# A change to a kernel

A Trainium2 kernel in raw Bass. Each change is traced through the code before it is run; then its result is given, and at the end why.

## The inputs

The reference program's inputs, by name, type and shape:

~~~text
r_item_emb_d128: float32 [2048, 128]
r_item_id: int32 [2048]
r_likes_level: int32 [2048]
r_views_level: int32 [2048]
r_item_seq: int32 [2048, 50]
L0_rec_item_table: float32 [91718, 128]
L0_rec_cate_table: float32 [11, 128]
L0_rec_mm_w: float32 [128, 128]
L0_rec_mm_b: float32 [128]
L0_rec_mm_ln_g: float32 [128]
L0_rec_mm_ln_b: float32 [128]
L0_rec_aw1: float32 [512, 64]
L0_rec_ab1: float32 [64]
L0_rec_aw2: float32 [64, 1]
L0_rec_ab2: float32 [1]
L0_rec_se_w1: float32 [5, 2]
L0_rec_se_b1: float32 [2]
L0_rec_se_w2: float32 [2, 5]
L0_rec_se_b2: float32 [5]
L0_rec_bil_W: float32 [4, 128, 128]
L0_rec_cross_K: float32 [2, 1920, 1920]
L0_rec_cross_bias: float32 [2, 1920]
L0_rec_w1: float32 [1920, 512]
L0_rec_b1: float32 [512]
L0_rec_ln1g: float32 [512]
L0_rec_ln1b: float32 [512]
L0_rec_w2: float32 [512, 256]
L0_rec_b2: float32 [256]
L0_rec_ln2g: float32 [256]
L0_rec_ln2b: float32 [256]
L0_rec_w3: float32 [256, 1]
L0_rec_b3: float32 [1]
~~~

## The kernel

This version passes the check below. Parts that the changes do not touch are left out, as marked.

~~~python
from contextlib import ExitStack
import concourse.bass as bass
from concourse import mybir
ALU = mybir.AluOpType
ACT = mybir.ActivationFunctionType
AX = mybir.AxisListType
F32 = mybir.dt.float32
F32R = mybir.dt.float32r
I32 = mybir.dt.int32
P = 128
EMB = 128
SEQ = 50
HID = 64
FIELDS = 5
FEATS = FIELDS + FIELDS * (FIELDS - 1) // 2
TILES = (4, 4, 4, 4)
# ... lines 17 to 20 left out
GRP = 10
SUB = 5
NG = SEQ // GRP
# ... lines 24 to 30 left out
SBUFS = 3
BANKS = 3
# ... lines 33 to 35 left out
DMA = 16
# ... lines 37 to 47 left out
for _name, _n in (("g1", 4), ("lb1", 4), ("g2", 2), ("lb2", 2), ("w3", 2 * TPC * TPC), ("cb", 2 * FEATS), ("ab1t", 1), ("aw2h", 2)):
# ... lines 49 to 51 left out
BLOCKS = 2 * FEATS * UNITS
STREAM = BLOCKS + FEATS
STEPS = 2 * FEATS
EARLY = 2
EXTRA = FEATS * UNITS
LEAD = 3
OPEN_TILES = 3
OPEN_STEPS = LEAD + NG * OPEN_TILES
EARLY_AT = OPEN_STEPS
# ... lines 61 to 69 stand in the diff
class Step:
# ... lines 71 to 81 stand in the diff
    plan[-1].last = True
    for k in range(FEATS):
        plan.append(Step(0, k, (0, EARLY), k * UNITS))
        plan[-1].early = True
    for c in range(CHUNKS):
# ... lines 87 to 92 stand in the diff
    where = group_steps()
# ... lines 94 to 112 stand in the diff
def link(eng, sem, ins):
    ins.then_inc(sem, 1)
    eng.wait_ge(sem, 1).then_inc(sem, -1)
def build(nc, idx_d, table_d, cate_d, embT_d, rows_d, cols_d, mmw_d, aw1_d, bil_d, kx_d, w1_d, w2_d, out_d, ntiles):
    assert sum(TILES) == ntiles
    with ExitStack() as ctx:
# ... lines 119 to 122 left out
        def sem(name):
            return ctx.enter_context(nc.semaphore(name))
        dnn_d = nc.dram_tensor("dnn_scratch", (ntiles, P, FEATS, P), F32, kind="Internal").ap()
        img_d = nc.dram_tensor("img_scratch", (ntiles, P, EMB), F32, kind="Internal").ap()
        xps = ps("xps", [P, BANKS + 1, 512])
        FCB = BANKS
# ... lines 129 to 135 stand in the diff
        spare = xps[:, 0:2, :].rearrange("p k n -> p (k n)")
        tps2 = spare[:, 0:SUB * P]
        gps2 = spare[:, SUB * P:(SUB + 1) * P]
        hscore2 = xps[:, 2, 0:GRP]
        x_at = -(-nc.sbuf_base // 32) * 32
        x1f = sb("x1f", [P, TPC, FEATS, P])
        x0f = sb("x0f", [P, TPC, FEATS, P])
        assert nc.sbuf_base == x_at + 8 * TPC * FEATS * P
        X1l = nc.alloc_sbuf_tensor_at("X1l", [P, TPC, FEATS, P], F32R, offset=x_at)
        X0l = nc.alloc_sbuf_tensor_at("X0l", [P, TPC, FEATS, P], F32R, offset=x_at + 4 * TPC * FEATS * P)
        X0h = sb("X0h", [P, TPC, FEATS, P], F32R)
        X1h = sb("X1h", [P, TPC, FEATS, P], F32R)
# ... lines 148 to 153 left out
        eT = sb("eT", [P, 2, SUB * P])
# ... lines 155 to 158 left out
        tT = sb("tT", [P, 2, P])
# ... lines 160 to 169 left out
        cb = tiny[:, 0:2]
# ... lines 171 to 183 left out
        tgt = sb("tgt", [P, EMB])
# ... lines 185 to 199 left out
        ident = sb("ident", [P, P])
# ... lines 201 to 216 left out
        def col(name, k, n=1):
            a, _ = COLS[name]
            return cols[:, a + k:a + k + n]
# ... lines 220 to 232 left out
        img_landed = [sem(f"img_landed{i}") for i in range(SBUFS)]
        act_done = sem("act_done")
# ... lines 235 to 242 left out
        x_ready = sem("x_ready")
        x0_free = sem("x0_free")
        bank_free = sem("bank_free")
# ... lines 246 to 250 left out
        feat_landed = [sem(f"feat_landed{i}") for i in range(SBUFS)]
        e_landed = [sem(f"e_landed{i}") for i in range(NG)]
        S_free = sem("S_free")
        tp_ready = sem("tp_ready")
        tp_free = sem("tp_free")
        tp2_ready = sem("tp2_ready")
        tp2_free = sem("tp2_free")
        eT_ready = sem("eT_ready")
        eT_free = sem("eT_free")
# ... lines 260 to 263 left out
        weighed = sem("weighed")
        e_free = sem("e_free")
        sum_done = sem("sum_done")
# ... lines 267 to 272 stand in the diff
        m_ready = sem("m_ready")
        fvar_ready = sem("fvar_ready")
        fsd_ready = sem("fsd_ready")
        tgt_ready = sem("tgt_ready")
        tT_ready = sem("tT_ready")
# ... lines 278 to 292 left out
        plan = make_plan()
        opening, early = plan[:EARLY_AT], plan[EARLY_AT:CHUNK_AT]
# ... lines 295 to 306 left out
        def by_tile(x, tiles):
            return x.rearrange("p (t b) -> p t b", b=P)[:, tiles[0]:tiles[1], :]
        def some(x, p):
            return x[:, p.tiles[0]:p.tiles[1], p.n, :]
        def fresh(p):
            return some((x1f, x0f)[p.layer], p)
        def e_sub(g, u, s):
            return e[:, g * GRP + 2 * s + u, :]
        block = ctx.enter_context(nc.Block())
        @block.sync
        def _(sp):
            sp.dma_start(idx_all[:], idx_d).then_inc(idx_in, DMA)
            sp.dma_start(dn[:].rearrange("p f b -> p (f b)"), embT_d).then_inc(img_in, DMA)
            sp.dma_start(mmw, mmw_d).then_inc(img_in, DMA)
            sp.dma_start(img_rows.rearrange("p q n -> p (q n)"), rows_d[:, 0:IMG_ROWS]).then_inc(img_in, DMA)
            sp.dma_start(rows[:], rows_d[:, IMG_ROWS:NROWS]).then_inc(consts_in, DMA)
            sp.dma_start(cols[:], cols_d).then_inc(consts_in, DMA)
            sp.dma_start(aw1, aw1_d.rearrange("(q p) n -> p q n", p=P)).then_inc(consts_in, DMA)
            sp.dma_start(bil[:], bil_d.rearrange("i d e -> d i e")).then_inc(late_in, DMA)
            sp.dma_start(w2[:], w2_d.rearrange("(k p) n -> p k n", p=P)).then_inc(late_in, DMA)
            for w in range(TOTAL):
# ... lines 328 to 331 left out
                sp.dma_start(raw[:, raw_slot(w), 0:width(w)], src).then_inc(raw_landed[raw_slot(w)], DMA)
            sp.wait_ge(out_stored, CHUNKS * DMA)
        @block.gpsimd
        def _(pool):
            nc.gpsimd.memset(ident[:], 0.0).then_inc(ident_z, 1)
# ... lines 337 to 339 left out
            pool.wait_ge(idx_in, DMA)
            def gather(dst, table, t, s, landed):
# ... lines 342 to 344 left out
                ).then_inc(landed, DMA)
# ... lines 346 to 352 left out
            for t in range(ntiles):
                for g in range(NG):
# ... lines 355 to 358 left out
                    for s in range(g * GRP, (g + 1) * GRP):
                        gather(e[:, s, :], table_d, t, s, e_landed[g])
                        if (s + 1) % (GRP if t < OPEN_TILES else SUB) == 0:
                            pool.wait_ge(e_landed[g], (t * GRP + s + 1 - g * GRP) * DMA)
        @block.tensor
        def _(pe):
            mm = nc.tensor.matmul
            def images():
                pe.wait_ge(img_in, 3 * DMA)
# ... lines 368 to 379 stand in the diff
                for s in range(SUB):
                    last = nc.tensor.transpose(tps2[:, s * P:(s + 1) * P], e_sub(g, 1, s), ident[:])
                if swing:
# ... lines 383 to 388 stand in the diff
                nc.tensor.transpose(gps, tgt[:], ident[:]).then_inc(tp_ready, 1)
            def hidden(shared=True):
                pe.wait_ge(te_ready, 1).then_inc(te_ready, -1)
                for a, b in ((0, 512), (512, SUB * P)):
                    if a and shared:
                        pe.wait_ge(hscore_free, 1).then_inc(hscore_free, -1)
                    for u in range(2):
                        last = mm(hsum[u * HID:(u + 1) * HID, a:b], A12[:], eT[:, u, a:b], start=True, stop=False)
                    if b == SUB * P:
                        last.then_inc(eT_free, 2)
                    for u in range(2):
                        last = mm(hsum[u * HID:(u + 1) * HID, a:b], A3[:], teT[:, u, a:b], start=False, stop=True)
                last.then_inc(h_ready, 1)
            def score(to=hscore):
                pe.wait_ge(hid_ready, 1).then_inc(hid_ready, -1)
                for s in range(SUB):
                    last = mm(to[:, 2 * s:2 * s + 2], hidT[:, s * P:(s + 1) * P], col("aw2h", 0, 2), start=True, stop=True)
                last.then_inc(score_ready, 1)
            def head_share(t):
                par = t % 2
                pe.wait_ge(tT_ready, 1).then_inc(tT_ready, -1)
                pe.wait_ge(bank4_free, 1).then_inc(bank4_free, -1)
                mm(mps[:, P:2 * P], A02[:], tT[:, par, :], start=True, stop=True)
                mm(mps[:, 2 * P:2 * P + 1], tT[:, par, :], avec[:], start=True, stop=True).then_inc(m_ready, 1)
# ... lines 413 to 418 left out
            def tail_turn(t):
                pe.wait_ge(se_ready, 1).then_inc(se_ready, -1)
                pe.wait_ge(tp_free, 1).then_inc(tp_free, -1)
                for f in range(FIELDS):
                    last = nc.tensor.transpose(tps[:, f * P:(f + 1) * P], S[:, t % SBUFS, f, :], ident[:])
                last.then_inc(tp_ready, 1)
            def tail_bilinear():
                pe.wait_ge(seT_ready, 1).then_inc(seT_ready, -1)
                pe.wait_ge(bank4_free, 1).then_inc(bank4_free, -1)
                for i in range(4):
                    last = mm(mps[:, i * P:(i + 1) * P], bil[:, i, :], dn[:, i, :], start=True, stop=True)
                last.then_inc(m_ready, 1)
# ... lines 431 to 438 stand in the diff
                pe.wait_ge(w_ready, 1).then_inc(w_ready, -1)
                for i in range(KG):
                    k = kg * KG + i
                    if p.n == 0:
                        pe.wait_ge(x_ready, 1).then_inc(x_ready, -1)
# ... lines 444 to 446 left out
                    m2 = mm(out, wl, Xh[:, a:b, k, :], start=False, stop=(k == FEATS - 1))
                    if i == 0:
                        m0.then_inc(split_free, 1)
                        if p.chunk and p.k == 0 and kg == 0:
# ... lines 451 to 455 left out
            def w1_products(c):
                T = TILES[c]
                assert T > 1
                tiles = [b for b in (0, 1, 3, 2) if b < T]
                whole = FEATS - LOOK if c == CHUNKS - 1 else FEATS
                order = [(k, b) for k in range(whole) for b in tiles] + [(k, b) for b in range(T) for k in range(whole, FEATS)]
                for k, b in order:
                    if b == 0:
                        pe.wait_ge(w_ready, 1).then_inc(w_ready, -1)
                        pe.wait_ge(x_ready, 1).then_inc(x_ready, -1)
                    if k == 0 and b < BANKS:
                        pe.wait_ge(bank_free, 1).then_inc(bank_free, -1)
# ... lines 468 to 486 left out
                for b in range(T, BANKS):
                    pe.wait_ge(bank_free, 1).then_inc(bank_free, -1)
# ... lines 489 to 511 left out
            def fc_w3(T):
                pe.wait_ge(bank4_free, 1).then_inc(bank4_free, -1)
                for js in pairs(T):
                    pe.wait_ge(g_ready, 1).then_inc(g_ready, -1)
                    for j in js:
                        for k in range(H2 // P):
                            last = mm(mps[0:T, 0:P], col("w3", (k * TPC + j) * TPC, T), g2T([j], k)[:, 0, :],
                                      start=(j == 0 and k == 0), stop=(j == T - 1 and k == H2 // P - 1))
                last.then_inc(logits_ready, 1)
            def opening_step(p):
                if p.summed:
                    pe.wait_ge(hscore_free, 1).then_inc(hscore_free, -1)
                    score(hscore2)
                if p.open:
                    hidden(shared=p.last)
                if p.pair is not None:
                    tail_bilinear()
                if p.lift is not None:
# ... lines 530 to 542 stand in the diff
                T, k = p.fc, p.k
                products(p, 0)
                if T and 2 <= k < T + 2:
                    fc_turn1(k - 2)
                if p.open:
                    hidden()
                if p.pair is not None:
                    tail_bilinear()
                if p.grp:
# ... lines 552 to 558 stand in the diff
                    fc_turn2(pairs(T)[0])
                if T > 2 and k == T + 4:
                    fc_turn2(pairs(T)[1])
                if T and k == T + 5:
                    fc_w3(T)
                products(p, 2)
                if T and 2 <= k < T + 2:
# ... lines 566 to 572 stand in the diff
            images()
            pe.wait_ge(ident_ok, 1)
            pe.wait_ge(consts_ok, 1)
            for p in opening:
                if p.lift == 0:
# ... lines 578 to 587 stand in the diff
                if j < T:
                    fc_turn1(j, j)
                if j:
                    fc_w2(j - 1, j - 1)
            for q, js in enumerate(pairs(T)):
# ... lines 593 to 595 left out
        def _(act):
            af = nc.scalar.activation
            def done(ins):
                link(act, act_done, ins)
            def images():
                act.wait_ge(img_var, 1).then_inc(img_var, -1)
                af(img_sd, img_mv[:, :, 1], ACT.Sqrt, bias=eps[:]).then_inc(img_sd_ready, 1)
                act.wait_ge(img_norm, 1).then_inc(img_norm, -1)
                flat = dn[:].rearrange("p t n -> p (t n)")
                af(flat, flat, ACT.Gelu).then_inc(img_gelu, 1)
                act.wait_ge(img_gelu, 1).then_inc(img_gelu, -1)
                act.dma_start(img_d.rearrange("t p n -> p t n"), dn[:]).then_inc(img_stored, DMA)
                act.wait_ge(img_stored, DMA)
# ... lines 609 to 620 stand in the diff
                if swing is not None:
                    af(tT[:, swing % 2, :], gps2, ACT.Copy).then_inc(tT_ready, 1)
                done(af(eT[:, 1, :], tps2, ACT.Copy))
                act.sem_inc(tp2_free, 1)
                act.sem_inc(eT_ready, 1)
            def copy_tT(t):
                act.wait_ge(tp_ready, 1).then_inc(tp_ready, -1)
                done(af(tT[:, t % 2, :], gps, ACT.Copy))
                act.sem_inc(tp_free, 1)
                act.sem_inc(tT_ready, 1)
            def exps(g):
                act.wait_ge(sc_ready, 1).then_inc(sc_ready, -1)
                if g:
                    af(corr[:, g:g + 1], nmax[:, g - 1:g], ACT.Exp, scale=-1.0, bias=nmax[:, g:g + 1])
                done(af(pw[:], sc[:, g, :], ACT.Exp, bias=nmax[:, g:g + 1], accum_out=gsum[:, g:g + 1]))
                act.sem_inc(p_ready, 1)
            def weigh(g):
                for s in range(GRP):
                    x = e[:, g * GRP + s, :]
                    last = af(x, x, ACT.Copy, scale=pw[:, s:s + 1])
                last.then_inc(weighed, 1)
            def tail_gate():
                act.wait_ge(gate_ready, 1).then_inc(gate_ready, -1)
                af(g5[:], g5[:], ACT.Exp, scale=-1.0).then_inc(gexp_ready, 1)
            def tail_copy(t, opened=False):
                if 0 < t <= TILES[0]:
                    act.wait_ge(dn_free, 1).then_inc(dn_free, -1)
                elif t:
                    act.wait_ge(dnn_stored, DMA * (t - TILES[0]))
# ... lines 650 to 653 left out
                else:
                    act.wait_ge(tp_ready, 1).then_inc(tp_ready, -1)
                    done(af(dn[:, 0:FIELDS, :].rearrange("p s b -> p (s b)"), tps, ACT.Copy))
                    act.sem_inc(tp_free, 1)
                act.sem_inc(S_free, 1)
                act.sem_inc(seT_ready, 1)
            def tail_store(t):
                act.wait_ge(dn_full, 1).then_inc(dn_full, -1)
                act.dma_start(dnn_d[t], dn[:, 0:FEATS, :]).then_inc(dnn_stored, DMA)
            def tail_hi(j):
                act.wait_ge(dn_full, 1).then_inc(dn_full, -1)
                af(X0h[:, j, :, :], dn[:, 0:FEATS, :], ACT.Copy).then_inc(hi_done, 1)
            def w_hi(w):
                rs, n = raw_slot(w), width(w)
                act.wait_ge(raw_landed[rs], DMA).then_inc(raw_landed[rs], -DMA)
                if w >= LOOK:
                    act.wait_ge(split_free, 1).then_inc(split_free, -1)
                af(Wh[:, split_slot(w), 0:n], raw[:, rs, 0:n], ACT.Copy).then_inc(hi_done, 1)
            def rows_load(c):
                act.wait_ge(x1_free, 1).then_inc(x1_free, -1)
                act.wait_ge(dnn_stored, DMA * (BASE[c] + TILES[c] - TILES[0]))
                for i, (a, b) in enumerate(LOADS):
                    act.dma_start(x1f[:, 0:TILES[c], a:b, :],
                                  dnn_d[BASE[c]:BASE[c] + TILES[c], :, a:b, :].rearrange("t p f b -> p t f b")).then_inc(rows_landed[i], DMA)
            def r_hi(c, k):
                for i, (a, _) in enumerate(LOADS):
                    if k == a:
                        act.wait_ge(rows_landed[i], c * DMA)
                act.wait_ge(x0_free, 1).then_inc(x0_free, -1)
                T = TILES[c]
                af(X0h[:, 0:T, k, :], x1f[:, 0:T, k, :], ACT.Copy).then_inc(hi_done, 1)
            def x_hi(p):
                act.wait_ge(xnew_ready, 1).then_inc(xnew_ready, -1)
                af(some((X1h, X0h)[p.layer], p), fresh(p), ACT.Copy).then_inc(xhi_done, 1)
            def fc_sd(T):
                act.wait_ge(fvar_ready, 1).then_inc(fvar_ready, -1)
                af(fsd[:, 0:T], fmv[:, 0:T, 1], ACT.Sqrt, bias=eps[:]).then_inc(fsd_ready, 1)
# ... lines 691 to 708 left out
            def fc_exp(c):
                T = TILES[c]
                act.wait_ge(logits_ready, 1).then_inc(logits_ready, -1)
                if c:
                    act.wait_ge(out_stored, c * DMA)
# ... lines 714 to 716 left out
            def fc_out(c):
                act.wait_ge(probs_ready, 1).then_inc(probs_ready, -1)
                act.dma_start(out_d[BASE[c]:BASE[c] + TILES[c], :], probs[0:TILES[c], :]).then_inc(out_stored, DMA)
            def load_table(func):
                done(af(warm, eps[:], func))
            def unit(w):
                if w + LOOK < TOTAL:
                    w_hi(w + LOOK)
            def opening_step(p):
                if p.fetch is not None:
                    head_fetch(p.fetch)
                if p.lift is not None:
                    tail_copy(p.lift, opened=True)
# ... lines 730 to 736 stand in the diff
                    copy_tT(p.swing)
                if p.gate is not None:
                    tail_gate()
                if p.summed:
                    exps(p.summed[1])
# ... lines 742 to 747 stand in the diff
                    r_hi(c, FEATS - 1)
                if T and k == T + 6:
                    fc_exp(c - 1)
                if T and k == T + 7:
                    fc_out(c - 1)
                if p.pair is not None:
                    tail_copy(p.pair)
                unit(p.first)
                if p.fetch is not None:
                    head_fetch(p.fetch)
                if p.summed:
                    exps(p.summed[1])
                    weigh(p.summed[1])
                if p.prev:
                    x_hi(p.prev)
                if p.gate is not None:
                    tail_gate()
                if p.grp:
                    copy_eT(0)
                unit(p.first + 1)
# ... lines 768 to 774 stand in the diff
                    fc_gelu2(pairs(T)[0])
# ... lines 776 to 785 stand in the diff
                for k in range(FEATS):
                    unit(EXTRA + c * STREAM + BLOCKS + k)
                    if k == 0:
                        x_hi(chunks[c][-1])
# ... lines 790 to 794 left out
            act.sem_inc(S_free, SBUFS)
            act.sem_inc(tp_free, 1)
            act.sem_inc(tp2_free, 1)
            act.sem_inc(eT_free, 2)
            act.wait_ge(consts_ok, 1).then_inc(consts_ok, -1)
            images()
            for p in opening:
                opening_step(p)
                if p.k == 6:
# ... lines 804 to 813 stand in the diff
            fc_sd(T)
            load_table(ACT.Gelu)
            for j in range(T):
# ... lines 817 to 820 left out
            for q, js in enumerate(pairs(T)):
# ... lines 822 to 826 left out
        def _(dve):
# ... lines 828 to 850 left out
            def head_aim(t):
                par, b = t % 2, t % SBUFS
                dve.wait_ge(img_landed[b], (t // SBUFS + 1) * DMA)
                dve.wait_ge(feat_landed[b], (t // SBUFS + 1) * (3 * DMA))
                done(v.tensor_tensor(tgt[:], S[:, b, 2, :], S[:, b, 3, :], ALU.add))
                dve.sem_inc(tgt_ready, 1)
                done(v.tensor_scalar(keep[:, par, :], idx_all[:, t, 0:SEQ], 0.0, None, ALU.not_equal))
                done(v.tensor_scalar(mbias[:, par, :], idx_all[:, t, 0:SEQ], 0.0, MASKED, ALU.is_equal, ALU.mult))
            def head_neg(t):
                par = t % 2
                dve.wait_ge(m_ready, 1).then_inc(m_ready, -1)
                done(v.tensor_scalar(negT[:, par, :], mps[:, P:2 * P], col("ab1t", 0), -1.0, ALU.add, ALU.mult))
                done(v.tensor_scalar(cb[:, par:par + 1], mps[:, 2 * P:2 * P + 1], aconst[:], None, ALU.add))
                dve.sem_inc(bank4_free, 1)
            def times_target(t):
                par = t % 2
                dve.wait_ge(eT_ready, 2).then_inc(eT_ready, -2)
                v.tensor_tensor(teT[:].rearrange("p u (s b) -> p (u s) b", b=P), eT[:].rearrange("p u (s b) -> p (u s) b", b=P),
                                tT[:, par:par + 1, :].to_broadcast([P, GRP, P]), ALU.mult).then_inc(te_ready, 1)
            def hidden_max(t):
                par = t % 2
                dve.wait_ge(h_ready, 1).then_inc(h_ready, -1)
                v.tensor_tensor(hidT[:].rearrange("p (s b) -> p s b", s=SUB), hsum.rearrange("p (s b) -> p s b", s=SUB),
                                negT[:, par:par + 1, :].to_broadcast([P, SUB, P]), ALU.max).then_inc(hid_ready, 1)
            def softmax_max(t, g, scores=hscore):
                par = t % 2
                k = slice(g * GRP, (g + 1) * GRP)
                dve.wait_ge(score_ready, 1).then_inc(score_ready, -1)
                done(v.scalar_tensor_tensor(out=sc[:, g, :], in0=scores, scalar=cb[:, par:par + 1], in1=keep[:, par, k],
                                            op0=ALU.add, op1=ALU.mult))
                dve.sem_inc(hscore_free, 1)
                done(v.tensor_tensor(sc[:, g, :], sc[:, g, :], mbias[:, par, k], ALU.add))
                done(v.tensor_reduce(gmax[:], sc[:, g, :], AX.X, ALU.max))
                before = nmax[:, g - 1:g] if g else -LEAST
                v.tensor_scalar(nmax[:, g:g + 1], gmax[:], -1.0, before, ALU.mult, ALU.min).then_inc(sc_ready, 1)
# ... lines 886 to 894 left out
            def history(t, g):
                par = t % 2
                softmax_sum(g)
                dve.wait_ge(weighed, 1).then_inc(weighed, -1)
                x = e[:, g * GRP:(g + 1) * GRP, :].rearrange("p s d -> p d s")
                done(v.tensor_reduce(hist[:] if g else acc[:, par, :], x, AX.X, ALU.add))
                dve.sem_inc(e_free, 1)
                if g:
                    done(v.scalar_tensor_tensor(out=acc[:, par, :], in0=acc[:, par, :], scalar=corr[:, g:g + 1],
                                                in1=hist[:], op0=ALU.mult, op1=ALU.add))
            def tail_fold(t):
# ... lines 906 to 921 left out
            def tail_gate_apply(t):
                b = t % SBUFS
                dve.wait_ge(gexp_ready, 1).then_inc(gexp_ready, -1)
                done(v.tensor_scalar(g5[:], g5[:], 1.0, None, ALU.add))
                done(v.reciprocal(g5[:], g5[:]))
                done(v.tensor_tensor(S[:, b, :, :], S[:, b, :, :],
                                     g5[:].rearrange("p (f o) -> p f o", o=1).to_broadcast([P, FIELDS, EMB]), ALU.mult))
                dve.sem_inc(se_ready, 1)
            def tail_pairs():
                dve.wait_ge(m_ready, 1).then_inc(m_ready, -1)
                at = FIELDS
                for i in range(4):
                    n = FIELDS - 1 - i
                    v.tensor_tensor(dn[:, at:at + n, :], dn[:, i + 1:FIELDS, :],
                                    mps[:, i * P:(i + 1) * P].rearrange("p (o b) -> p o b", o=1).to_broadcast([P, n, P]),
                                    ALU.mult).then_inc(dve_done, 1)
                    at += n
                dve.wait_ge(dve_done, 4).then_inc(dve_done, -4)
                dve.sem_inc(bank4_free, 1)
                dve.sem_inc(dn_full, 1)
            def tail_lo(j):
                dve.wait_ge(hi_done, 1).then_inc(hi_done, -1)
                hi = X0h[:, j, :, :].bitcast(F32)
                done(v.tensor_tensor(X0l[:, j, :, :], dn[:, 0:FEATS, :], hi, ALU.subtract))
                dve.sem_inc(dn_free, 1)
# ... lines 947 to 954 left out
            def r_lo(c, k):
                T = TILES[c]
                dve.wait_ge(hi_done, 1).then_inc(hi_done, -1)
                v.tensor_tensor(X0l[:, 0:T, k, :], x1f[:, 0:T, k, :], X0h[:, 0:T, k, :].bitcast(F32),
                                ALU.subtract).then_inc(x_ready, 1)
            def x_sum(p):
                v.tensor_tensor(fresh(p), some(X0h, p).bitcast(F32), some(X0l, p).bitcast(F32), ALU.add).then_inc(sum_done, 1)
# ... lines 962 to 968 stand in the diff
                dve.sem_inc(bank_free, 1)
                if p.layer == 1:
                    done(v.tensor_tensor(fresh(p), fresh(p), some(X1h, p).bitcast(F32), ALU.add))
                    done(v.tensor_tensor(fresh(p), fresh(p), some(X1l, p).bitcast(F32), ALU.add))
                dve.sem_inc(xnew_ready, 1)
                if p.k == STEPS - 1 and p.chunk + 1 < CHUNKS:
                    dve.sem_inc(x1_free, 1)
            def x_lo(p):
                Xh, Xl = ((X1h, X1l), (X0h, X0l))[p.layer]
                dve.wait_ge(xhi_done, 1).then_inc(xhi_done, -1)
                low = v.tensor_tensor(some(Xl, p), fresh(p), some(Xh, p).bitcast(F32), ALU.subtract)
                if not p.early:
                    low.then_inc(x_ready, 1)
            def unit(w):
                if w + LOOK < TOTAL:
                    w_lo(w + LOOK)
            def unit_out(w):
                if w + LOOK < TOTAL:
                    w_out()
# ... lines 988 to 1015 left out
            def h1_bias(b):
                done(v.tensor_tensor(h1[:, b, :], xps[:, b, :], row("b1"), ALU.add))
                dve.sem_inc(bank_free if b < BANKS else bank4_free, 1)
            def h1_rest(c):
# ... lines 1020 to 1022 left out
                if TILES[c] < BANKS:
                    dve.sem_inc(bank_free, BANKS - TILES[c])
            def opening_step(p):
# ... lines 1026 to 1029 left out
                if p.open:
                    hidden_max(p.open[0])
                if p.grp:
                    times_target(p.grp[0])
                if p.pair is not None:
                    tail_pairs()
                if p.gate is not None:
                    tail_gate_apply(p.gate)
                if p.summed:
                    history(*p.summed)
                if p.fold is not None:
                    tail_fold(p.fold)
                if p.aim is not None:
# ... lines 1043 to 1048 stand in the diff
                if c and k == 0:
                    r_lo(c, FEATS - 1)
                if prev:
                    x_sum(prev)
                if p.summed:
                    softmax_max(*p.summed)
                if T and k == 0:
                    h1_rest(c - 1)
                unit(p.first)
                if prev:
                    x_scale(prev)
                unit_out(p.first)
                if T and 3 <= k < T + 3:
                    fc_bias2(k - 3)
                if p.neg is not None:
                    head_neg(p.neg)
                if prev:
                    x_end(prev)
# ... lines 1067 to 1069 left out
                if p.open:
                    hidden_max(p.open[0])
                if p.summed:
                    history(*p.summed)
                unit(p.first + 1)
# ... lines 1075 to 1094 stand in the diff
                    head_aim(p.aim)
                if T and k == 0:
                    for j in range(T):
# ... lines 1098 to 1105 left out
            def w1_stage(c):
                for k in range(FEATS):
                    if k == 0:
                        x_sum(chunks[c][-1])
                        x_scale(chunks[c][-1])
                        x_end(chunks[c][-1])
                    if k == FEATS - 1 and c + 1 < CHUNKS:
                        dve.wait_ge(mm_done, 1).then_inc(mm_done, -1)
                        h1_bias(0)
                    unit(EXTRA + c * STREAM + BLOCKS + k)
                    unit_out(EXTRA + c * STREAM + BLOCKS + k)
                    if k == 0:
                        x_lo(chunks[c][-1])
# ... lines 1119 to 1125 stand in the diff
            dve.wait_ge(consts_in, (NCONST - 1) * DMA)
            done(v.tensor_tensor(A02[:, 0:HID], aw1[:, 0, :], aw1[:, 2, :], ALU.add))
            done(v.tensor_copy(A02[:, HID:2 * HID], A02[:, 0:HID]))
            part = x1f[:, 0, 2, 0:HID]
# ... lines 1130 to 1137 left out
            done(v.tensor_scalar(col("cb", 0, FEATS), col("cb", 0, FEATS), 1.0, None, ALU.add))
            dve.sem_inc(consts_ok, 2)
            dve.wait_ge(idx_in, DMA)
            images()
            for p in opening:
                opening_step(p)
                if p.k == 6:
                    for w in range(LOOK):
                        w_lo(w)
# ... lines 1147 to 1156 stand in the diff
                dve.wait_ge(mm_done, 1).then_inc(mm_done, -1)
                h1_bias(j)
                fc_stats(j, h1[:, j, :])
            if T < BANKS:
                dve.sem_inc(bank_free, BANKS - T)
# ... lines 1162 to 1169 left out
def kernel(**inputs):
# ... lines 1171 to 1175 left out
    tiles = batch // P
# ... lines 1177 to 1204 left out
    for name, a in host.items():
        a = np.ascontiguousarray(a)
        arrays[f"in_{name}"] = a
        args.append(nc.dram_tensor(f"in_{name}", a.shape, mybir.dt.from_np(a.dtype), kind="ExternalInput").ap())
# ... lines 1209 to 1212 left out
~~~

## The check

Each version is built for the chip and then run in the instruction-level simulator with its race detector on. The run must end, and the outputs must be finite and agree with the reference within bounds. A version can fail by a data race, a semaphore race, a deadlock, NaN or inf, wrong values, a read of memory that it has not written, or a refusal by the build. The simulator fills memory that was never written with NaN and refuses most reads of bytes that still belong to an earlier tile.

## Change 1, to the kernel above

~~~diff
--- before.py
+++ after.py
@@ -61,9 +61,8 @@
 CHUNK_AT = EARLY_AT + FEATS
 def group_steps():
     where = [[LEAD + NG * j + g for g in range(NG)] for j in range(OPEN_TILES)]
-    where.append([EARLY_AT + k for k in (1, 3, 5, 7, 9)])
-    where.append([EARLY_AT + k for k in (11, 13)] + [CHUNK_AT + k for k in (1, 3, 5)])
-    where += [[CHUNK_AT + k for k in ks] for ks in ((7, 8, 9, 11, 12), (14, 15, 16, 17, 18), (20, 21, 22, 23, 24))]
+    where += [[EARLY_AT + 2 * (NG * j + g) for g in range(NG)] for j in range(3)]
+    where += [[CHUNK_AT + FEATS + NG * j + g for g in range(NG)] for j in range(2)]
     for c in range(1, CHUNKS - 1):
         where += [[CHUNK_AT + STEPS * c + 1 + 6 * j + g for g in range(NG)] for j in range(4)]
     return where
@@ -71,11 +70,14 @@
     def __init__(self, chunk, k, tiles=None, first=None):
         self.chunk, self.k, self.tiles, self.first = chunk, k, tiles, first
         self.layer, self.n = (None, None) if chunk is None else divmod(k, FEATS)
-        self.early = self.last = False
+        self.early = self.half = self.last = False
+        self.takes_bank2 = chunk == 0 and k == FEATS + 2
+        self.to_bank2 = False
+        self.bank = None if chunk is None else self.n % BANKS
         self.prev = None
-        self.grp = self.open = self.summed = None
+        self.grp = self.timed = self.open = self.scored = self.summed = None
         self.fetch = self.aim = self.swing = self.share = self.neg = None
-        self.fold = self.gate = self.lift = self.pair = None
+        self.fold = self.gate = self.lift = self.pair = self.spread = None
         self.fc = TILES[chunk - 1] if chunk else 0
 def make_plan():
     plan = [Step(None, k) for k in range(OPEN_STEPS)]
@@ -87,6 +89,9 @@
         for k in range(STEPS):
             tiles = (EARLY if c == 0 and k < FEATS else 0, TILES[c])
             plan.append(Step(c, k, tiles, EXTRA + c * STREAM + k * UNITS))
+    for i, p in enumerate(plan[EARLY_AT:EARLY_AT + 2 * FEATS]):
+        p.half, p.bank = True, i % 2
+        p.to_bank2 = i == 2 * (FEATS - 1)
     for p, q in zip(plan, plan[1:]):
         if p.chunk is not None and q.chunk == p.chunk:
             q.prev = p
@@ -94,19 +99,37 @@
     assert len(where) == sum(TILES)
     for t, ks in enumerate(where):
         for g, k in enumerate(ks):
-            plan[k].grp = plan[k + 1].open = plan[k + 2].summed = (t, g)
-            assert plan[k].chunk is None or plan[k].swing is None
-        s, last = ks[0], ks[-1]
-        if s < OPEN_STEPS:
+            if plan[k].half:
+                opened = k + 2
+                scored = opened + 1 if plan[opened].half else opened
+            else:
+                opened = scored = k + 1
+                if plan[opened].half:
+                    scored = opened + 1
+                elif plan[opened].chunk is None and not plan[opened].last:
+                    scored = None
+            summed = k + 2 if scored is None else scored + 1
+            plan[k].grp = plan[k + 1 if plan[k].half else k].timed = (t, g)
+            assert plan[opened].open is plan[summed].summed is None
+            plan[opened].open = plan[summed].summed = (t, g)
+            if scored is not None:
+                assert plan[scored].scored is None
+                plan[scored].scored = (t, g)
+        s = ks[0]
+        if s < OPEN_STEPS or t == OPEN_TILES:
             fetch, aim, swing = max(s - 5, 0), s - 3, s - 2
+        elif s <= CHUNK_AT + STEPS:
+            fetch, aim, swing = s - 6, s - 4, s - 2
         else:
             fetch, aim, swing = s - 6, s - 4, s - 1
             assert plan[swing].grp is None
-        plan[fetch].fetch = plan[aim].aim = plan[swing].swing = plan[s - 1].share = plan[s].neg = t
-        plan[last + 2].fold = plan[last + 3].gate = plan[last + 4].lift = plan[last + 5].pair = t
+        plan[fetch].fetch = plan[aim].aim = plan[swing].swing = plan[s - 1].share = t
+        plan[s + 1 if plan[s].half else s].neg = t
+        gate = summed if plan[summed].half else summed + 1
+        plan[summed].fold = plan[gate].gate = plan[gate + 1].lift = plan[gate + 2].pair = t
+        plan[gate + 3 if plan[gate + 2].half and t != TILES[0] - 1 else gate + 2].spread = t
         if t >= SBUFS:
-            lifted = where[t - SBUFS][-1] + 4
-            assert fetch > (lifted if lifted < OPEN_STEPS else lifted + 1)
+            assert any(p.pair == t - SBUFS for p in plan[:fetch])
     return plan
 LOADS = ((0, 8), (8, FEATS))
 SPLITS = {4: (0, 1), 5: (2, 3), 6: (4,), 7: (5,), 8: (6,), 9: (7,), 10: (8, 9), 11: (10,), 12: (11,), 13: (12,), 14: (13,)}
@@ -129,7 +152,9 @@
         mps = xps[:, FCB, :]
         aps = ps("aps", [P, 2 * 512])
         tps = aps[:, 0:SUB * P]
-        gps = aps[:, SUB * P:(SUB + 1) * P]
+        gps = aps[:, 6 * P:7 * P]
+        tps6 = aps[:, 0:6 * P]
+        tps4 = xps[:, 2, 0:4 * P]
         hps = ps("hps", [P, 2 * 512])
         hsum = hps[:, 0:SUB * P]
         hscore = hps[:, SUB * P:SUB * P + GRP]
@@ -267,6 +292,7 @@
         scaled = sem("scaled")
         hid_ready = sem("hid_ready")
         hscore_free = sem("hscore_free")
+        bank2_free = sem("bank2_free")
         score_ready = sem("score_ready")
         lo_done = sem("lo_done")
         bank4_free = sem("bank4_free")
@@ -368,12 +394,15 @@
                 for t in range(ntiles):
                     last = mm(xps[:, t // 4, (t % 4) * P:(t % 4 + 1) * P], dn[:, t, :], mmw, start=True, stop=True)
                 last.then_inc(img_mm, 1)
-            def transposes(t, g, u):
+            def transposes(t, g, u, swing=False):
                 if u == 0:
                     pe.wait_ge(e_landed[g], (t + 1) * (DMA * GRP))
                 pe.wait_ge(tp_free, 1).then_inc(tp_free, -1)
                 for s in range(SUB):
                     last = nc.tensor.transpose(tps[:, s * P:(s + 1) * P], e_sub(g, u, s), ident[:])
+                if swing:
+                    pe.wait_ge(tgt_ready, 1).then_inc(tgt_ready, -1)
+                    last = nc.tensor.transpose(gps, tgt[:], ident[:])
                 last.then_inc(tp_ready, 1)
             def transposes2(t, g, swing):
                 pe.wait_ge(tp2_free, 1).then_inc(tp2_free, -1)
@@ -383,6 +412,16 @@
                     pe.wait_ge(tgt_ready, 1).then_inc(tgt_ready, -1)
                     last = nc.tensor.transpose(gps2, tgt[:], ident[:])
                 last.then_inc(tp2_ready, 1)
+            def transposes10(t, g, swing):
+                pe.wait_ge(e_landed[g], (t + 1) * (DMA * GRP))
+                pe.wait_ge(tp_free, 1).then_inc(tp_free, -1)
+                for i in range(GRP):
+                    out = tps6[:, i * P:(i + 1) * P] if i < 6 else tps4[:, (i - 6) * P:(i - 5) * P]
+                    last = nc.tensor.transpose(out, e_sub(g, i // SUB, i % SUB), ident[:])
+                if swing:
+                    pe.wait_ge(tgt_ready, 1).then_inc(tgt_ready, -1)
+                    last = nc.tensor.transpose(gps, tgt[:], ident[:])
+                last.then_inc(tp_ready, 1)
             def head_turn():
                 pe.wait_ge(tgt_ready, 1).then_inc(tgt_ready, -1)
                 pe.wait_ge(tp_free, 1).then_inc(tp_free, -1)
@@ -431,8 +470,10 @@
             def products(p, kg):
                 Xh, Xl = (X0h, X0l) if p.layer == 0 else (X1h, X1l)
                 a, b = p.tiles
-                out = by_tile(xps[:, p.n % BANKS, :], p.tiles)
-                if kg == 0:
+                out = by_tile(xps[:, p.bank, :], p.tiles)
+                if kg == 0 and p.takes_bank2:
+                    pe.wait_ge(bank2_free, 1).then_inc(bank2_free, -1)
+                elif kg == 0:
                     pe.wait_ge(bank_free, 1).then_inc(bank_free, -1)
                 w = p.first + kg
                 high, low = split_slot(w), raw_slot(w)
@@ -530,13 +571,29 @@
                     tail_turn2(p.lift)
                 if p.last:
                     transposes(*p.grp, 0)
-                    transposes(*p.grp, 1)
+                    transposes(*p.grp, 1, p.swing is not None)
                     score()
                 elif p.grp:
                     transposes(*p.grp, 0)
                     transposes2(*p.grp, p.swing is not None)
                 elif p.swing is not None:
                     head_turn()
+                if p.share is not None:
+                    head_share(p.share)
+            def half_step(p):
+                products(p, 0)
+                if p.scored:
+                    score()
+                if p.open:
+                    hidden()
+                if p.lift is not None:
+                    tail_turn(p.lift)
+                if p.grp:
+                    transposes10(*p.grp, p.swing is not None)
+                if p.pair is not None:
+                    tail_bilinear()
+                products(p, 1)
+                products(p, 2)
                 if p.share is not None:
                     head_share(p.share)
             def step(p):
@@ -552,7 +609,7 @@
                     transposes(*p.grp, 0)
                 products(p, 1)
                 if p.grp:
-                    transposes(*p.grp, 1)
+                    transposes(*p.grp, 1, p.swing is not None)
                 elif p.swing is not None:
                     head_turn()
                 if T and k == T + 3:
@@ -566,7 +623,7 @@
                     fc_w2(k - 2)
                 if p.share is not None:
                     head_share(p.share)
-                if p.open:
+                if p.scored:
                     score()
                 if p.lift is not None:
                     tail_turn(p.lift)
@@ -578,10 +635,10 @@
                     pe.wait_ge(late_in, 2 * DMA)
                 opening_step(p)
             for p in early:
-                step(p)
+                half_step(p)
             for c in range(CHUNKS):
                 for p in chunks[c]:
-                    step(p)
+                    (half_step if p.half else step)(p)
                 w1_products(c)
             T = TILES[-1]
             for j in range(T + 1):
@@ -609,12 +666,25 @@
             def head_fetch(t):
                 b = t % SBUFS
                 act.dma_start(S[:, b, 3, :], img_d[t]).then_inc(img_landed[b], DMA)
-            def copy_eT(u):
+            def copy_eT(u, swing=None):
                 act.wait_ge(tp_ready, 1).then_inc(tp_ready, -1)
                 act.wait_ge(eT_free, 1).then_inc(eT_free, -1)
+                if swing is not None:
+                    af(tT[:, swing % 2, :], gps, ACT.Copy).then_inc(tT_ready, 1)
                 done(af(eT[:, u, :], tps, ACT.Copy))
                 act.sem_inc(tp_free, 1)
                 act.sem_inc(eT_ready, 1)
+            def copy_eT10(swing):
+                act.wait_ge(tp_ready, 1).then_inc(tp_ready, -1)
+                act.wait_ge(eT_free, 2).then_inc(eT_free, -2)
+                if swing is not None:
+                    af(tT[:, swing % 2, :], gps, ACT.Copy).then_inc(tT_ready, 1)
+                flat = eT[:].rearrange("p u n -> p (u n)")
+                af(flat[:, 0:6 * P], tps6, ACT.Copy).then_inc(act_done, 1)
+                af(flat[:, 6 * P:GRP * P], tps4, ACT.Copy).then_inc(act_done, 1)
+                act.wait_ge(act_done, 2).then_inc(act_done, -2)
+                act.sem_inc(tp_free, 1)
+                act.sem_inc(eT_ready, 2)
             def copy_eT2(swing):
                 act.wait_ge(tp2_ready, 1).then_inc(tp2_ready, -1)
                 act.wait_ge(eT_free, 1).then_inc(eT_free, -1)
@@ -730,7 +800,7 @@
                 if p.grp:
                     copy_eT(0)
                     if p.last:
-                        copy_eT(1)
+                        copy_eT(1, p.swing)
                     else:
                         copy_eT2(p.swing)
                 elif p.swing is not None:
@@ -742,6 +812,29 @@
                     weigh(p.summed[1])
                 if p.pair is not None:
                     tail_hi(p.pair)
+            def half_step(p):
+                unit(p.first)
+                if p.fetch is not None:
+                    head_fetch(p.fetch)
+                if p.summed:
+                    exps(p.summed[1])
+                    weigh(p.summed[1])
+                unit(p.first + 1)
+                if p.prev:
+                    x_hi(p.prev)
+                unit(p.first + 2)
+                if p.gate is not None:
+                    tail_gate()
+                if p.spread is not None and p.spread < TILES[0]:
+                    tail_hi(p.spread)
+                elif p.spread is not None:
+                    tail_store(p.spread)
+                if p.lift is not None:
+                    tail_copy(p.lift)
+                if p.grp:
+                    copy_eT10(p.swing)
+                    if p.to_bank2:
+                        act.sem_inc(bank2_free, 1)
             def step(p):
                 c, k, T = p.chunk, p.k, p.fc
                 if c and k == 0:
@@ -768,7 +861,7 @@
                 if T and 2 <= k < T + 2:
                     fc_gelu1(k - 2)
                 if p.grp:
-                    copy_eT(1)
+                    copy_eT(1, p.swing)
                 elif p.swing is not None:
                     copy_tT(p.swing)
                 if T and k == T + 3:
@@ -776,10 +869,8 @@
                 if T > 2 and k == T + 4:
                     fc_gelu2(pairs(T)[1])
                 unit(p.first + 2)
-                if p.pair is not None and p.pair < TILES[0]:
-                    tail_hi(p.pair)
-                elif p.pair is not None:
-                    tail_store(p.pair)
+                if p.spread is not None:
+                    tail_store(p.spread)
                 if T and k in (1, T + 2):
                     fc_sd(T)
             def w1_stage(c):
@@ -804,10 +895,10 @@
                     for w in range(LOOK):
                         w_hi(w)
             for p in early:
-                step(p)
+                half_step(p)
             for c in range(CHUNKS):
                 for p in chunks[c]:
-                    step(p)
+                    (half_step if p.half else step)(p)
                 w1_stage(c)
             T = TILES[-1]
             load_table(ACT.Sqrt)
@@ -962,7 +1053,7 @@
             def x_scale(p):
                 dve.wait_ge(sum_done, 1).then_inc(sum_done, -1)
                 dve.wait_ge(mm_done, 1).then_inc(mm_done, -1)
-                v.scalar_tensor_tensor(out=fresh(p), in0=by_tile(xps[:, p.n % BANKS, :], p.tiles), scalar=col("cb", p.k),
+                v.scalar_tensor_tensor(out=fresh(p), in0=by_tile(xps[:, p.bank, :], p.tiles), scalar=col("cb", p.k),
                                        in1=fresh(p), op0=ALU.add, op1=ALU.mult).then_inc(scaled, 1)
             def x_end(p):
                 dve.wait_ge(scaled, 1).then_inc(scaled, -1)
@@ -1043,6 +1134,44 @@
                     head_aim(p.aim)
                 if p.pair is not None:
                     tail_lo(p.pair)
+            def half_step(p):
+                prev = p.prev
+                if p.summed:
+                    softmax_max(*p.summed)
+                unit(p.first)
+                unit_out(p.first)
+                if prev:
+                    x_sum(prev)
+                    x_scale(prev)
+                    x_end(prev)
+                unit(p.first + 1)
+                unit_out(p.first + 1)
+                if p.timed:
+                    times_target(p.timed[0])
+                if p.neg is not None:
+                    head_neg(p.neg)
+                if p.open and not p.grp:
+                    hidden_max(p.open[0])
+                if prev:
+                    x_lo(prev)
+                unit(p.first + 2)
+                unit_out(p.first + 2)
+                if p.open and p.grp:
+                    hidden_max(p.open[0])
+                if p.summed:
+                    history(*p.summed)
+                if p.fold is not None:
+                    tail_fold(p.fold)
+                if p.gate is not None:
+                    tail_gate_apply(p.gate)
+                if p.aim is not None:
+                    head_aim(p.aim)
+                if p.spread is not None:
+                    tail_pairs()
+                    if p.spread < TILES[0]:
+                        tail_lo(p.spread)
+                    if p.spread == TILES[0] - 1:
+                        dve.sem_inc(x_ready, FEATS)
             def step(p):
                 c, k, T = p.chunk, p.k, p.fc
                 prev = p.prev
@@ -1075,20 +1204,16 @@
                 if prev:
                     x_lo(prev)
                 unit_out(p.first + 1)
-                if p.pair is not None:
+                if p.spread is not None:
                     tail_pairs()
-                if p.grp:
-                    times_target(p.grp[0])
+                if p.timed:
+                    times_target(p.timed[0])
                 unit(p.first + 2)
                 unit_out(p.first + 2)
                 if T and k == T + 6:
                     fc_probs(c - 1)
                 if p.gate is not None:
                     tail_gate_apply(p.gate)
-                if p.pair is not None and p.pair < TILES[0]:
-                    tail_lo(p.pair)
-                    if p.pair == TILES[0] - 1:
-                        dve.sem_inc(x_ready, FEATS)
                 if p.fold is not None:
                     tail_fold(p.fold)
                 if p.aim is not None:
@@ -1119,7 +1244,7 @@
                     if c + 1 < CHUNKS:
                         for r in SPLITS.get(k, ()):
                             r_lo(c + 1, r)
-            dve.sem_inc(bank_free, BANKS)
+            dve.sem_inc(bank_free, 2)
             dve.sem_inc(bank4_free, 1)
             dve.sem_inc(hscore_free, 1)
             done(v.memset(eps[:], EPS))
@@ -1147,10 +1272,10 @@
                         w_out()
             dve.sem_inc(x_ready, FEATS)
             for p in early:
-                step(p)
+                half_step(p)
             for c in range(CHUNKS):
                 for p in chunks[c]:
-                    step(p)
+                    (half_step if p.half else step)(p)
                 w1_stage(c)
             c, T = CHUNKS - 1, TILES[-1]
             for j in range(T):
~~~

### Trace

1. The diff, in order.
- `group_steps`: new step numbers for tiles 3 to 6.
- `Step`: adds `half`, `bank`, `timed`, `scored`, `spread`, `takes_bank2`, `to_bank2`.
- `make_plan`: marks 30 half steps with banks 0 and 1; open, score and tail steps are reassigned.
- PSUM: `gps` moves to `aps` 768:896; `tps6` is `aps` 0:768; `tps4` is all of `xps` bank 2.
- New semaphore `bank2_free`.
- PE: `transposes` takes a swing; `transposes10`, `half_step` and the bank choice in `products`.
- ACT: `copy_eT(u, swing)`, `copy_eT10`, `half_step`, `tail_store` by `spread`.
- DVE: `half_step`, `tail_pairs` by `spread`, `bank_free` seeded 2.

2. Plan numbers. FEATS = 15, OPEN_STEPS = 18, CHUNK_AT = 33, half steps are 18..47.
- Groups: t2 13..17; t3 18,20,..,26; t4 28..36; t5 38..46; t6 48..52; t7 53..57; t8 starts at 64. The count is 3+3+2+8 = 16, as the assert asks.
- (2,3): k=17−1 opens and scores at 17, summed 18. (2,4): opens 18, scores 19, summed 20. (3,0): opens 20, scores 21, summed 22. (5,3): opens 46, scores 47, summed 48. (5,4): opens and scores 48, summed 49. (6,0): 49, 49, 50. No step gets two, so the `is None` asserts hold.
- Tails gate/lift/pair/spread: t2 20/21/22/23; t3 30/31/32/32; t4 40/41/42/43; t5 50/51/52/52; t7 60/61/62/62.
- Fetch against pair of t−3: t3 13 after 12, t4 22 after 17, t5 32 after 22, t6 42 after 32, t7 47 after 42, t8 58 after 52. The `any(...)` assert holds. t8's swing is 63, which has no group.

3. Do two `bank_free` tokens protect banks 0 and 1? Half step i uses bank i%2 and takes the token from `x_end` of i−2, the same bank. Step 48 (n=0, bank 0) takes that of 46; step 49 (bank 1) that of 47. Step 50 (n=2) has `takes_bank2` and waits on `bank2_free`; step 51 (bank 0) takes the token of 48. Step 50's own `x_end` adds the third token, so `w1_products` sees three. The counts balance.

4. Bank 2 as `tps4`. Its last use is the group at step 46, where i = 28 = 2*(15−1), so `to_bank2` is set. `act.sem_inc(bank2_free, 1)` follows `act.wait_ge(act_done, 2)`, after both copies completed. At the front, `hscore2` lies in bank 2 and (2,2) reads it at step 17. PE at 17 runs `score(hscore2)`, then `hidden(shared=True)`, whose `hscore_free` wait needs that DVE read done. `transposes10` at 18 comes later on the queue. No conflict there.

5. Opening `tps2` in banks 0 and 1 against products at 18. The last `copy_eT2` is at 16; `hidden` at 17 needs `te_ready`, which needs `eT_ready` of 2 from both copies. The reads are finished before step 18.

6. Could `times_target` overwrite `teT` while `hidden` still reads it? `eT_free` rises before the A3 matmuls, so `eT_ready` alone would not protect it. In half steps `timed` stands ahead of `if p.open and not p.grp`. Timed steps are odd, 19..47; opens are 18,20,..,46, every one a group step. So the later `if p.open and p.grp: hidden_max` runs, waiting `h_ready`, one step before the next `times_target`. At 48, the full step runs `hidden_max` before `times_target`. `h_ready` closes it.

7. `hscore` and the score chain: score at 21, softmax first in DVE step 22, and `hidden` at 22 waits `hscore_free`. Step 47 scores (5,3), DVE 48 reads it, `hidden(5,4)` at 48 waits for it, then `score` at the end of 48. One token throughout.

8. `times_target(4,0)` runs at 29 ahead of `head_neg` there, so the chain through `m_ready` does not cover `tT`. ACT wrote `tT` at 26, then `copy_eT10` waits for its two later copies before `eT_ready`. ScalarE's queue is strict FIFO per the Trainium skill's PSUM page; FIFO alone speaks of issue, but the two `eT` copies at 28 sit behind `tp_ready` and many waits. PE's `head_share(4)` at the end of 27 also waited `tT_ready`, before its step 28 transposes, whose `tp_ready` starts the copies at 28. That gives a semaphore path to DVE.

9. Double-buffered tile state. Parity-1 `keep` is rewritten by `head_aim(7)` at 49, while (5,4) is summed at 49: `softmax_max` is earlier on DVE and its reads are closed by `done`. `tT[1]` at 51 follows t5's last timing at 47. `negT` and `cb`: t6 at 48 after t4's sum at 40; t7 at 53 after 49.

10. `mps` tokens, in order: bilinear(1) 17, share(3) end of 17, neg 19, bilinear(2) 22, pairs 23, share(4) 27, neg 29, bilinear(3) 32, share(5) 37, neg 39, bilinear(4) 42, pairs 43, share(6) 47, neg 48, bilinear(5) 52, share(7) end of 52. Each `m_ready` has one next consumer.

11. Deadlock in a half step? ACT's third `unit` plausibly waits for `split_free` from PE's `products(p, 2)`; PE reaches that after `transposes10`, which needs only `tp_free` from the previous copy or lift. Lifts are odd (21, 31, 41), groups even. `copy_eT10` at the end waits `eT_free` 2, given by `hidden`, earlier in PE's same step. At gate steps DVE `tail_fold` feeds ACT `tail_gate`, then `tail_gate_apply`; both have their units behind them. No cycle appears.

12. Step 32: `tail_hi(3)` waits `dn_full` from DVE's `tail_pairs`, then `tail_lo`, then 15 on `x_ready`. PE's step 33 waits for it, but step 32 on PE does not. `hi_done` order is three units and then the tail on both engines. `dn_free`: `tail_copy(3)` at 31 follows `tail_lo(2)` at 23; `tail_copy(4)` at 41 follows 32.

13. Gathers. (6,4) at 52 needs `e_free` from history (5,4) at 49, and (4,0) at 28 from (3,0) at 22. The pool's feature-gather lines are left out; S rows free at 21, 31, 41 and 52, and are needed for `aim` at 34, 44, 49 and 60.

14. Operands: `tps6` ends at byte 3072 of 4096, each 128-wide transpose stays within one bank, and `tps4` fills exactly 2 KiB. `flat` order u*640 + s*128 equals `e_sub(g, i // SUB, i % SUB)`. `gps` is read by ACT before `tp_free`, which follows later completed copies on the FIFO engine.

15. Weighing. No printed line leads to a failure. The riskiest new access is `tps4` in bank 2, closed by the `hscore_free` wait in `hidden(shared=True)` at the start and by `bank2_free` at the end. The residual risk is a hang through the unprinted pool lines. The forecast is a pass.

Verdict before the run: it passes the check (chance of passing: 82 in 100).

### Result

The version passed the check. It also gave the right result on a Trainium2 chip.

## Why change 1 passed

A near version deadlocked:

~~~text
DeadlockException: Deadlock detected!
simulate(): machine quiescent with 5 timeline(s) still parked — deadlock:
  Core 0: DVE waits for ACT, ACT waits for PE, PE waits for DVE.
  Core 0: DVE is stuck at I-19717 (EventSemaphore, just before kernel.py:1041): hi_done (Sem129) is 0 and must be >= 1. ACT I-15086 (Activation, kernel.py:741) would add 1, but comes 1 instruction after I-15085, where ACT is stuck; 462 more instructions would add to it.
[cut]
~~~

From that version to this one:

~~~diff
--- before.py
+++ after.py
@@ -128,5 +128,5 @@
         gate = summed if plan[summed].half else summed + 1
         plan[summed].fold = plan[gate].gate = plan[gate + 1].lift = plan[gate + 2].pair = t
-        plan[gate + 3 if plan[gate + 2].half else gate + 2].spread = t
+        plan[gate + 3 if plan[gate + 2].half and t != TILES[0] - 1 else gate + 2].spread = t
         if t >= SBUFS:
             assert any(p.pair == t - SBUFS for p in plan[:fetch])
@@ -591,8 +591,8 @@
                 if p.grp:
                     transposes10(*p.grp, p.swing is not None)
+                if p.pair is not None:
+                    tail_bilinear()
                 products(p, 1)
                 products(p, 2)
-                if p.pair is not None:
-                    tail_bilinear()
                 if p.share is not None:
                     head_share(p.share)
~~~

Tile 3 is where it could most easily break. `products` for chunk 0, k = 0 (step 33, still a half step) waits for `x_ready` at every k because `p.n == 0`. Those 15 increments come only from DVE's `dve.sem_inc(x_ready, FEATS)`, behind `tail_pairs` and `tail_lo` at the step whose `spread` is `TILES[0] - 1`.

Here `and t != TILES[0] - 1` puts that spread at step 32 with the pair. PE needs nothing from it at 32, and `tail_bilinear()` stands ahead of the last two products there. So DVE reaches the increments in its own step 32, behind nothing that PE's step 33 must do first.

In the near version `gate + 3` is 33. PE then waits for `x_ready` in `products(p, 0)` before it reaches `m0.then_inc(split_free, 1)`. ACT, in `w_hi` (kernel.py:741 counts to its `af(Wh...` line), waits for `split_free`. DVE's `unit` waits for `hi_done`, ahead of the `sem_inc` at the end of its half step. The message gives the same ring and shows `hi_done` at 0; PE's wait, and that ACT's is the one for `split_free`, are read from the code.

The rule comes from the code and the message: an engine must not hold an increment behind work that needs something the waiter does only after its wait for that increment. The moved `tail_bilinear()` was changed in the same edit; either line alone was not run.

The trace in hindsight. One clause of step 11 is false: `transposes10` needs not only `tp_free` but also `e_landed[g]` and, with a swing, `tgt_ready`; the pass shows no ring through either. Step 12 decided it: `tail_hi(3)`, `tail_lo` and 15 on `x_ready` fall in step 32, and "PE's step 33 waits for it, but step 32 on PE does not". It did not say what a spread at 33 would do, and step 15 named `tps4` as the riskiest access instead, so the real hazard was closed but not recognised. The recount gives t3 pair and spread 32, the 16 rows of groups, and the bank tokens as stated.

Step 11's "plausibly" was a guess about a wait that `w_hi` prints. Step 13 rested partly on left-out pool lines; the pass shows no hang there in the simulator. The separate chip run gave the right result.

To carry over. When tail work that releases operands is moved between pipeline steps, find the first step whose consumer waits for the release, and check that the producing engine reaches the increment before any wait that this consumer feeds only after its own wait for the release.
